# A change to a kernel

A Trainium2 kernel in raw Bass. Each change is traced through the code before it is run; then its result is given, and at the end why.

## The inputs

From the reference program:

~~~python
kernel_name = 'mk_flamingo_gated_d4_seqx_r8_3ce2c0'
~~~

The reference program's inputs, by name, type and shape:

~~~text
x: float32 [16, 128, 256]
fside_S2_0: float32 [128]
ctx_2048: float32 [16, 128, 256]
mask_BxS2_ik0: int32 [16, 128]
mask_BxSxS2_ff0: float32 [16, 128, 128]
g_xattn: float32 [4]
g_ffn: float32 [4]
L0_xattn_k: float32 [16, 256]
L0_ffn_gate_w: float32 [256, 32]
L0_ffn_w_gate: float32 [32, 256, 96]
L0_ffn_w_up: float32 [32, 256, 96]
L0_ffn_w_down: float32 [32, 96, 256]
L1_xattn_Wq: float32 [256, 256]
L1_xattn_bq: float32 [256]
L1_xattn_Wk: float32 [256, 256]
L1_xattn_bk: float32 [256]
L1_xattn_Wv: float32 [256, 256]
L1_xattn_bv: float32 [256]
L1_xattn_Wo: float32 [256, 256]
L1_xattn_bo: float32 [256]
L1_xattn_ln_gamma: float32 [256]
L1_xattn_ln_beta: float32 [256]
L1_xattn_residual_scale: float32 []
L1_ffn_W_gate: float32 [16, 256]
L1_ffn_W_qkv: float32 [768, 256]
L2_xattn_wq: float32 [256, 2048]
L2_xattn_wk: float32 [256, 512]
L2_xattn_wv: float32 [256, 512]
L2_xattn_wo: float32 [2048, 256]
L2_xattn_wk_ctx: float32 [256, 512]
L2_xattn_wv_ctx: float32 [256, 512]
L2_xattn_q_norm_w: float32 [128]
L2_xattn_k_norm_w: float32 [128]
L2_ffn_gate_w: float32 [1024, 256]
L2_ffn_gate_b: float32 [1024]
L2_ffn_val_w: float32 [1024, 256]
L2_ffn_val_b: float32 [1024]
L2_ffn_out_w: float32 [256, 1024]
L2_ffn_out_b: float32 [256]
L3_xattn_wq: float32 [256, 256]
L3_xattn_bq: float32 [256]
L3_xattn_wk: float32 [256, 256]
L3_xattn_bk: float32 [256]
L3_xattn_wv: float32 [256, 256]
L3_xattn_bv: float32 [256]
L3_xattn_wo: float32 [256, 256]
L3_xattn_bo: float32 [256]
L3_ffn_w12: float32 [8, 256, 256]
L3_ffn_w3: float32 [8, 256, 128]
L3_ffn_router_w: float32 [8, 256]
L3_ffn_expert_bias: float32 [8]
L3_ffn_sw1: float32 [1024, 256]
L3_ffn_sw2: float32 [1024, 256]
L3_ffn_sw3: float32 [256, 1024]
~~~

## The kernel

This version passes the check below. Parts that the changes do not touch are left out, as marked.

~~~python
from contextlib import ExitStack
import concourse.bass as bass
import numpy as np
from concourse import mybir
ALU = mybir.AluOpType
ACT = mybir.ActivationFunctionType
AX = mybir.AxisListType
F32 = mybir.dt.float32
BF16 = mybir.dt.bfloat16
I32 = mybir.dt.int32
U16 = mybir.dt.uint16
B, P, C = 16, 128, 256
KC = C // P
NH, HD = 16, 16
# ... lines 15 to 22 left out
class Chain:
# ... lines 24 to 28 left out
    def __call__(self, ins):
        self.n += 1
        ins.then_inc(self.sem, 1)
# ... lines 32 to 58 left out
def after(eng, sem, v):
    if not (isinstance(v, int) and v <= 0):
        eng.wait_ge(sem, v)
class Phase:
    def __init__(self, nc, name):
        self.nc, self.name, self.ctx, self.sems = nc, name, ExitStack(), []
# ... lines 65 to 75 left out
    def sb(self, name, shape, dt=F32):
        return self.ctx.enter_context(self.nc.sbuf_tensor(f"{self.name}_{name}", shape, dt))
    def ps(self, name, dt=F32):
        cols = 512 if dt == F32 else 1024
        return self.ctx.enter_context(self.nc.psum_tensor(f"{self.name}_{name}", [P, cols], dt))
    def block(self):
        return self.ctx.enter_context(self.nc.Block())
class Norm:
    def __init__(self, ph, G, ps):
        self.G, self.ps = G, ps
        self.stat_steps, self.stats_ready, self.rstd_steps, self.xn_ready, self.xT_ps, self.xT_ready = (
            ph.sem(n) for n in ("stat_steps", "stats_ready", "rstd_steps", "xn_ready", "xT_ps", "xT_ready"))
# ... lines 88 to 105 left out
    def normalise(self, dve, b, p):
        dve.wait_ge(self.rstd_steps, 2 * b + 2)
        if self.ps is not None:
            after(dve, self.xT_ps, b - 1)
        dve.tensor_scalar(self.xn[p][:], self.G["x_all"][:, b, :], self.mv[p][:, 0:1], self.rstd[p][:, 0:1],
                          ALU.subtract, ALU.mult).then_inc(self.xn_ready, 1)
# ... lines 112 to 121 left out
    def scalar(self, act, b, p):
        act.wait_ge(self.xT_ps, b + 1)
        act.activation(self.xT[p][:].rearrange("p k t -> p (k t)"), self.ps[:, 0:C],
                       ACT.Copy).then_inc(self.xT_ready, 1)
# ... lines 126 to 149 left out
def phase_hyena(nc, D, G):
    HG, HI = 16, 8
    with Phase(nc, "hyena") as ph:
# ... lines 153 to 157 left out
        with Phase(nc, "hyA") as pa:
# ... lines 159 to 161 left out
            ctx = [pa.sb(f"ctx{i}", [P, C]) for i in range(2)]
# ... lines 163 to 167 left out
            const_in, gmat_ready, m1_ready, skip_ps, evac, added = (
                pa.sem(n) for n in ("const_in", "gmat_ready", "m1_ready", "skip_ps", "evac", "added"))
# ... lines 170 to 172 left out
            def _(sp):
                sp.dma_start(blockones[:], D["c_blockones"]).then_inc(const_in, 16)
                sp.dma_start(biascol[:], D["fside_S2_0"].rearrange("(p a) -> p a", a=1)).then_inc(const_in, 16)
                for p in range(2):
                    sp.dma_start(ctx[p][:], D["ctx_2048"][p]).then_inc(ctx_in[p], 16)
# ... lines 178 to 180 left out
                with sp.Fori(0, B // 2 - 1) as i:
                    for p in range(2):
                        sp.wait_ge(added, 2 * i + p + 1)
                        sp.wait_ge(nm.xT_ps, 2 * i + p + 1)
                        sp.dma_start(ctx[p][:], D["ctx_2048"][2 * i + 2 + p]).then_inc(ctx_in[p], 16)
# ... lines 186 to 191 left out
            def _(dve):
                dve.wait_ge(const_in, 32)
                dve.tensor_scalar(gmat[:], blockones[:], biascol[:, 0:1], None, ALU.mult).then_inc(gmat_ready, 1)
                def body(b, p):
# ... lines 196 to 198 left out
                    dve.tensor_tensor(m1[p][:], xn[p][:], ctx[p][:], ALU.mult).then_inc(m1_ready, 1)
                    dve.wait_ge(skip_ps, b + 1)
                    dve.tensor_tensor(skip[p][:], pD[:, p * C:(p + 1) * C], ctx[p][:], ALU.mult).then_inc(added, 1)
                    dve.wait_ge(added, b + 1)
# ... lines 203 to 325 left out
        with Phase(nc, "hyC") as pc:
            slot = [pc.sb(f"slot{i}", [P, KC, P]) for i in range(2)]
            pB = [pc.ps(f"pB{i}") for i in range(2)]
            copied, back_ps, added = (pc.sem(n) for n in ("copied", "back_ps", "added"))
            block = pc.block()
            @block.scalar
            def _(act):
                def turn(i, p, first):
# ... lines 334 to 336 left out
                    act.activation(slot[p][:], aT[:, :, bass.ds(b * P, P)], ACT.Copy).then_inc(copied, 1)
# ... lines 338 to 343 left out
            def _(pe):
                def turn(i, p, first):
                    b = 2 * i + p
                    pe.wait_ge(copied, b + 1)
                    if not first:
                        pe.wait_ge(added, b - 1)
# ... lines 350 to 358 left out
            def _(dve):
                with dve.Fori(0, B // 2) as i:
                    for p in range(2):
                        b = 2 * i + p
                        dve.wait_ge(back_ps, b + 1)
                        dve.scalar_tensor_tensor(x_all[:, b, :], pB[p][:, 0:C], tg[:, 0:1], x_all[:, b, :],
                                                 ALU.mult, ALU.add).then_inc(added, 1)
class LaneSums:
# ... lines 367 to 369 left out
        self.D, self.G = D, G
# ... lines 371 to 390 left out
    def finish(self, dve):
        dve.wait_ge(self.summed, B + 1)
        dve.tensor_copy(self.G["lane_sums"][0:self.ROWS, :], self.part[0][:, 0:1])
# ... lines 394 to 397 left out
        self.G, self.ps = G, ps
# ... lines 399 to 431 left out
def gated_mlp(nc, G, name, gate, w_gate, w_up, w_down, hidden, chunk, weights, loaded, lanes=None):
# ... lines 433 to 435 left out
    with Phase(nc, name) as ph:
# ... lines 437 to 445 left out
        (xT_ready, gu_ps, silu_done, hid_done, hidw_done, hT_ps, hT_ready, down_done, out_ps, added) = (
            ph.sem(n) for n in ("xT_ready", "gu_ps", "silu_done", "hid_done", "hidw_done", "hT_ps", "hT_ready",
# ... lines 448 to 464 left out
        def _(pool):
            def copy(b, p):
                pool.tensor_copy(xT[p][:], G["xnT"][:, :, bass.ds(b * P, P)]).then_inc(xT_ready, 1)
# ... lines 468 to 484 left out
        def _(pe):
            for s in loaded:
                pe.wait_ge(*s)
            def up(b, p, c, q, old):
                if c == 0:
                    pe.wait_ge(xT_ready, b + 1)
# ... lines 491 to 508 left out
            def down(b, p, c, q):
                pe.wait_ge(hT_ready, q + 1)
                if c == 0 and not (isinstance(b, int) and b < 2):
                    pe.wait_ge(added, b - 1)
# ... lines 513 to 528 left out
        def _(act):
# ... lines 530 to 536 left out
            def evacuate(c, q, old):
                act.wait_ge(hT_ps, q + 1)
                if old:
                    act.wait_ge(down_done, q - 1)
                act.activation(hT[c % 2][:].rearrange("p k t -> p (k t)"), pT[c % 2][:, 0:chunk],
                               ACT.Copy).then_inc(hT_ready, 1)
# ... lines 543 to 545 left out
        def _(dve):
            def finish(b, p):
                dve.wait_ge(down_done, b * NC + NC)
                x = G["x_all"][:, b, :]
                dve.scalar_tensor_tensor(x, pO[p][:, 0:C], G["tg"][:, gate:gate + 1], x,
                                         ALU.mult, ALU.add).then_inc(added, 1)
# ... lines 552 to 572 left out
def phase_gating0(nc, D, G):
    NE, TOPK = 32, 8
    CAP = 2 * (B * P * TOPK // NE)
    with Phase(nc, "gate0") as ph:
        pT, pL, pR = ph.ps("pT"), ph.ps("pL"), ph.ps("pR")
        nm = Norm(ph, G, pT)
        probs, replaced = ph.sb("probs", [P, B, NE]), ph.sb("replaced", [P, B, NE])
        mask, maskb = ph.sb("mask", [P, B, NE]), ph.sb("maskb", [P, B, NE], BF16)
        before, beforeb = ph.sb("before", [P, B, NE]), ph.sb("beforeb", [P, B, NE], BF16)
        top = ph.sb("top", [P, B, 8])
        red, rec = ph.sb("red", [P, B]), ph.sb("rec", [P, B])
        lower = ph.sb("lower", [P, P], BF16)
        onesb = ph.sb("onesb", [P, P], BF16)
        const_in, logits, steps, exp_done, masks, ranks = (
            ph.sem(n) for n in ("const_in", "logits", "steps", "exp_done", "masks", "ranks"))
# ... lines 588 to 597 left out
        def _(pe):
            pe.wait_ge(*G["loaded"]["small"])
            pe.wait_ge(const_in, 32)
            def turn(b, p):
                pe.wait_ge(nm.xT_ready, b + 1)
# ... lines 603 to 612 left out
        def _(act):
# ... lines 614 to 626 left out
            act.activation(probs[:], probs[:], ACT.Exp).then_inc(exp_done, 1)
        @block.vector
        def _(dve):
# ... lines 630 to 636 left out
            dve.wait_ge(exp_done, 1)
# ... lines 638 to 659 left out
    def __init__(self, ph, G, ps_q, ps_k, k_tiles=4):
        self.G, self.ps_q, self.ps_k, self.kt = G, ps_q, ps_k, k_tiles
# ... lines 662 to 686 left out
        last = pe.matmul(out, lhsT=xT[:, k, :], rhs=w[:, k, cols], start=(k == 0), stop=(k == KC - 1))
    return last
def phase_l1_attention(nc, D, G):
    W = G["W"]
    with Phase(nc, "l1x") as ph:
        pT, pQK, pV, pTq, pTk = (ph.ps(n) for n in ("pT", "pQK", "pV", "pTq", "pTk"))
        pS = [ph.ps("pS0"), ph.ps("pS1")]
        pO = ph.ps("pO")
        nm = Norm(ph, G, pT)
# ... lines 696 to 700 left out
        den, rec = ph.sb("den", [P, NH]), ph.sb("rec", [P, NH])
# ... lines 702 to 710 left out
        (mask_in, consts, cT_ready, qkv_ps, v_ready, sc_ps, clipped, exp_done, pv_done, den_steps, att_ready,
         attT_ps, attT_ready, out_ps, delta_ready, stats1, stats2, rstd2, zed_ready, tail_pool) = (
            ph.sem(n) for n in ("mask_in", "consts", "cT_ready", "qkv_ps", "v_ready", "sc_ps", "clipped", "exp_done",
# ... lines 714 to 745 left out
        def _(pe):
# ... lines 747 to 750 left out
            def qkv(b, p):
                pe.wait_ge(nm.xT_ready, b + 1)
# ... lines 753 to 767 left out
            def values(b, p, s):
                pe.wait_ge(exp_done, 4 * b + s + 1)
                if s == 0:
                    after(pe, att_ready, b)
                for m in range(4):
                    h = 4 * m + s
                    last = pe.matmul(pO[:, h * (HD + 1):(h + 1) * (HD + 1)], lhsT=ex[s % 2][:, m, :],
                                     rhs=v[p][:, h, :], start=True, stop=True)
                last.then_inc(pv_done, 1)
            def turn_out(b, p):
                pe.wait_ge(att_ready, b + 1)
                pe.wait_ge(nm.xT_ready, min(b + 3, B) if isinstance(b, int) else b + 3)
# ... lines 780 to 782 left out
            def out(b, p):
                pe.wait_ge(attT_ready, b + 1)
                pe.wait_ge(v_ready, min(b + 3, B) if isinstance(b, int) else b + 3)
                project(pe, pV[:, C:2 * C], attT, W["L1_xattn_Wo"]).then_inc(out_ps, 1)
# ... lines 787 to 792 left out
        def _(act):
            def exp(b, p, s):
                act.wait_ge(clipped, 4 * b + s + 1)
                after(act, pv_done, 4 * b + s - 1)
                act.activation(ex[s % 2][:].rearrange("p m t -> p (m t)"), sc[s % 2][:],
                               ACT.Exp).then_inc(exp_done, 1)
# ... lines 799 to 809 left out
        def _(dve):
# ... lines 811 to 840 left out
            def divide(b, p):
                o = pO[:, 0:NH * (HD + 1)].rearrange("p (h d) -> p h d", h=NH)
                dve.wait_ge(pv_done, 4 * b + 4)
                dve.tensor_scalar(den[:], o[:, :, HD:HD + 1].rearrange("p h d -> p (h d)"), 1.0 + 1e-8, None,
                                  ALU.mult).then_inc(den_steps, 1)
                dve.wait_ge(den_steps, 2 * b + 1)
                dve.reciprocal(rec[:], den[:]).then_inc(den_steps, 1)
                dve.wait_ge(den_steps, 2 * b + 2)
                after(dve, attT_ps, b)
                dve.tensor_tensor(heads(att[:]), o[:, :, 0:HD], bc(rec[:], HD), ALU.mult).then_inc(att_ready, 1)
            def out(b, p):
                dve.wait_ge(out_ps, b + 1)
# ... lines 853 to 869 left out
class HeadSoftmax:
    def __init__(self, ph, G, tq, pS, pP, pO, mask_id, mask_of, v_of, k_of):
        self.G, self.tq, self.pS, self.pP, self.pO = G, tq, pS, pP, pO
        self.mask_id, self.mask_of, self.v_of, self.k_of = mask_id, mask_of, v_of, k_of
        self.sc_ps, self.max_ready, self.exp_done, self.pT_ps, self.pT_ready, self.pv_done, self.norm_steps, self.normalised = (
            ph.sem(n) for n in ("sc_ps", "max_ready", "exp_done", "pT_ps", "pT_ready", "pv_done", "norm_steps",
                                "normalised"))
        self.negmax = [ph.sb(f"negmax{i}", [P, 4]) for i in range(2)]
        self.ex = [ph.sb(f"ex{i}", [P, 4, P]) for i in range(2)]
        self.exT = [ph.sb(f"exT{i}", [P, 4, P]) for i in range(2)]
        self.sums = [ph.sb(f"sums{i}", [P, 4, 4]) for i in range(2)]
        self.rec = ph.sb("rec", [P, NH])
# ... lines 882 to 892 left out
    def turn(self, pe, b, p, s):
        pe.wait_ge(self.exp_done, 4 * b + s + 1)
# ... lines 895 to 897 left out
        last.then_inc(self.pT_ps, 1)
    def values(self, pe, b, p, s):
        pe.wait_ge(self.pT_ready, 4 * b + s + 1)
        if s == 0:
            after(pe, self.normalised, b)
        for m in range(4):
            h = 4 * m + s
            last = pe.matmul(self.pO[:, h * HD:(h + 1) * HD], lhsT=self.exT[s % 2][:, m, :], rhs=self.v_of(p, h),
                             start=True, stop=True)
        last.then_inc(self.pv_done, 1)
# ... lines 908 to 914 left out
    def exp(self, act, b, p, s):
# ... lines 916 to 919 left out
        for m in range(4):
            ins = act.activation(self.ex[s % 2][:, m, :], self.pS[s % 2][:, m * P:(m + 1) * P], ACT.Exp,
                                 bias=self.negmax[s % 2][:, m:m + 1], accum_out=self.sums[p][:, m, s:s + 1])
        ins.then_inc(self.exp_done, 1)
# ... lines 924 to 930 left out
    def evacuate(self, dve, b, p, s):
        dve.wait_ge(self.pT_ps, 4 * b + s + 1)
        after(dve, self.pv_done, 4 * b + s - 1)
        dve.tensor_copy(self.exT[s % 2][:].rearrange("p m t -> p (m t)"), self.pP[:]).then_inc(self.pT_ready, 1)
# ... lines 935 to 940 left out
    def normalise(self, dve, out, b, p):
        dve.wait_ge(self.exp_done, 4 * b + 4)
        dve.reciprocal(self.rec[:], self.sums[p][:].rearrange("p m s -> p (m s)")).then_inc(self.norm_steps, 1)
        dve.wait_ge(self.pv_done, 4 * b + 4)
        dve.wait_ge(self.norm_steps, b + 1)
        dve.tensor_tensor(heads(out), heads(self.pO[:, 0:C]), bc(self.rec[:], HD),
                          ALU.mult).then_inc(self.normalised, 1)
def phase_l1_ffn(nc, D, G):
    W = G["W"]
    with Phase(nc, "l1f") as ph:
        pT, pQK, pV, pTq = (ph.ps(n) for n in ("pT", "pQK", "pV", "pTq"))
        pS = [ph.ps("pS0"), ph.ps("pS1")]
        pP, pO = ph.ps("pP"), ph.ps("pO")
        nm = Norm(ph, G, pT)
# ... lines 955 to 963 left out
        const_in, qkv_ps, gate_neg, gate_exp, steps, qkv_read, added = (
            ph.sem(n) for n in ("const_in", "qkv_ps", "gate_neg", "gate_exp", "steps", "qkv_read", "added"))
# ... lines 966 to 980 left out
        def _(pe):
# ... lines 982 to 989 left out
            def qkv(b, p):
                pe.wait_ge(nm.xT_ready, b + 1)
# ... lines 992 to 996 left out
        def _(act):
            def gate(b, p):
                act.wait_ge(gate_neg, b + 1)
                act.activation(g[:], pV[:, C:C + NH], ACT.Exp, bias=one[:, 0:1],
                               accum_out=total[:, 0:1]).then_inc(gate_exp, 1)
# ... lines 1002 to 1004 left out
        def _(dve):
# ... lines 1006 to 1036 left out
            def divide(b, p):
                sm.normalise(dve, att[:], b, p)
                dve.wait_ge(sm.normalised, b + 1)
                x = G["x_all"][:, b, :]
                dve.scalar_tensor_tensor(x, att[:], G["tg"][:, 5:6], x, ALU.mult, ALU.add).then_inc(added, 1)
            pipeline(dve, order, {"stats": lambda b, p: nm.vector(dve, b, p),
                                  "normalise": lambda b, p: nm.normalise(dve, b, p), "qkv": gate, "pick": pick,
                                  "rows": rows, "divide": divide,
                                  "ternary": lambda b, p: ternary.vector(dve, b, p), **sm.vector_steps(dve)})
def phase_l3_attention(nc, D, G):
    W = G["W"]
    with Phase(nc, "l3x") as ph:
        pT, pQK, pO, pTq, pTk = (ph.ps(n) for n in ("pT", "pQK", "pO", "pTq", "pTk"))
        pS = [ph.ps("pS0"), ph.ps("pS1")]
        pP = ph.ps("pP")
        nm = Norm(ph, G, None)
# ... lines 1053 to 1055 left out
        mask = [ph.sb(f"mask{i}", [P, P]) for i in range(2)]
        qwT = {n: ph.sb(f"w{n}T", [P, KC, C], BF16) for n in "qo"}
        sw = {n: ph.sb(f"sw{n}", [P, C]) for n in "qo"}
        bias = {n: ph.sb(f"b{n}", [P, C]) for n in "qo"}
# ... lines 1060 to 1069 left out
        (wsteps, w_ps, w_read, cT_ready, xq_ps, xqT_ready, kv_read, qkv_ps, q_steps, aq_ps, aqT_ready,
         out_ps, out_read, out_steps, added) = (
            ph.sem(n) for n in ("wsteps", "w_ps", "w_read", "cT_ready", "xq_ps", "xqT_ready", "kv_read", "qkv_ps",
                                "q_steps", "aq_ps", "aqT_ready", "out_ps", "out_read", "out_steps", "added"))
        mask_in = [ph.sem(f"mask_in{i}") for i in range(2)]
        sm = HeadSoftmax(ph, G, tq, pS, pP, pO, G["ident"],
                         lambda p: mask[p][:].unsqueeze(1).to_broadcast([P, 4, P]),
                         lambda p, h: v[p][:, h * HD:(h + 1) * HD], lambda p, m: tq.kT[p][:, m, :])
        order = (("stats", 0), ("xq", 1), ("S1", 2), ("P0", 2), ("quantA", 3), ("normalise", 0), ("S2", 2), ("P1", 2),
                 ("aq", 3), ("V0", 2), ("quantX", 0), ("qkv", 1), ("S3", 2), ("P2", 2), ("rows", 1), ("V1", 2),
                 ("P3", 2), ("turn", 1), ("out", 3), ("V2", 2), ("S0", 1), ("V3", 2), ("divide", 2))
        block = ph.block()
        @block.sync
        def _(sp):
            for p in range(2):
                sp.dma_start(mask[p][:], D["mask_BxSxS2_ff0"][p]).then_inc(mask_in[p], 16)
            with sp.Fori(0, B // 2 - 1) as i:
                for p in range(2):
                    sp.wait_ge(sm.sc_ps, 4 * (2 * i + p + 1))
                    sp.dma_start(mask[p][:], D["mask_BxSxS2_ff0"][2 * i + 2 + p]).then_inc(mask_in[p], 16)
        @block.gpsimd
        def _(pool):
            def stats(b, p):
                nm.pool(pool, b, p)
                if not (isinstance(b, int) and b < 2):
# ... lines 1095 to 1098 left out
        def _(pe):
            for j, n in enumerate("qo"):
                pe.wait_ge(wsteps, 12 * j + 10)
                for ko in range(KC):
                    for ki in range(KC):
                        last = pe.transpose(pTb[:, (2 * ko + ki) * P:(2 * ko + ki + 1) * P],
                                            wq8[:, ko, ki * P:(ki + 1) * P], G["identb"][:])
                last.then_inc(w_ps, 1)
                for ko in range(KC):
                    pe.wait_ge(wsteps, 12 * j + 11 + ko)
                    pe.matmul(pQK[:, ko * P:(ko + 1) * P], lhsT=scale_cols[:], rhs=G["ident"][:], start=True,
                              stop=True).then_inc(w_ps, 1)
                pe.wait_ge(w_read, 2 * j + 2)
            def latest(b):
                return min(b + 3, B) if isinstance(b, int) else b + 3
            def turn_x(b, p):
# ... lines 1115 to 1117 left out
                for k in range(KC):
                    last = pe.transpose(pTb[:, k * P:(k + 1) * P], qx.q[:, k * P:(k + 1) * P], G["identb"][:])
                last.then_inc(xq_ps, 1)
            def turn_a(b, p):
# ... lines 1122 to 1124 left out
                for k in range(KC):
                    last = pe.transpose(pTb[:, C + k * P:C + (k + 1) * P], qa.q[:, k * P:(k + 1) * P], G["identb"][:])
# ... lines 1127 to 1135 left out
            def out(b, p):
                pe.wait_ge(aqT_ready, b + 1)
                pe.wait_ge(kv_read, latest(b))
                project(pe, pT[:, C:2 * C], aqT, qwT["o"]).then_inc(out_ps, 1)
# ... lines 1140 to 1145 left out
        def _(act):
# ... lines 1147 to 1150 left out
            def turn_a(b, p):
                act.wait_ge(aq_ps, b + 1)
                after(act, out_ps, b)
# ... lines 1154 to 1157 left out
        def _(dve):
# ... lines 1159 to 1161 left out
            for j, n in enumerate("qo"):
# ... lines 1163 to 1166 left out
                ch(dve.reciprocal(winv[:], wamax[:]))
# ... lines 1168 to 1180 left out
                dve.tensor_scalar(bias[n][:], W[f"L3_b{n}"][:, 0, :], {"q": 0.25, "o": 1.0}[n], None, ALU.mult)
# ... lines 1182 to 1187 left out
            def rows(b, p):
# ... lines 1189 to 1194 left out
                if not (isinstance(b, int) and b < 2):
# ... lines 1196 to 1198 left out
                dve.tensor_tensor(tq.q[:, :, 0:HD], heads(qpre[:]), heads(bias["q"][:]), ALU.add
                                  ).then_inc(tq.rows_ready, 1)
            def out(b, p):
                dve.wait_ge(out_ps, b + 1)
# ... lines 1203 to 1206 left out
                dve.tensor_tensor(outp[:], outp[:], bias["o"][:], ALU.add).then_inc(out_steps, 1)
                dve.wait_ge(out_steps, 2 * b + 2)
                x = G["x_all"][:, b, :]
                dve.scalar_tensor_tensor(x, outp[:], G["tg"][:, 3:4], x, ALU.mult, ALU.add).then_inc(added, 1)
            pipeline(dve, order, {**sm.vector_steps(dve), "stats": lambda b, p: nm.vector(dve, b, p),
                                  "normalise": lambda b, p: nm.normalise(dve, b, p), "quantX": quant_x,
                                  "quantA": quant_a, "rows": rows,
                                  "out": out, "divide": lambda b, p: sm.normalise(dve, att[:], b, p)})
class Quant:
    def __init__(self, ph, G, name, n, floor, peak_floor=None):
        self.G, self.floor, self.peak_floor = G, floor, peak_floor
# ... lines 1218 to 1222 left out
    def rounded(self, dve, b, x, x_ready, x_count=1, p=0):
# ... lines 1224 to 1233 left out
        dve.reciprocal(self.inv[:], step[:]).then_inc(self.steps, 1)
# ... lines 1235 to 1240 left out
def phase_l2_attention(nc, D, G):
    W, x_all = G["W"], G["x_all"]
    D4 = 4 * P
    with Phase(nc, "l2x") as ph:
        pT, pQ, pTq, pOT = (ph.ps(n) for n in ("pT", "pQ", "pTq", "pOT"))
        pS, pP = [ph.ps("pS0"), ph.ps("pS1")], [ph.ps("pP0"), ph.ps("pP1")]
        nm = Norm(ph, G, pT)
# ... lines 1248 to 1251 left out
        cos_q, sin_q, cos_k, sin_k = (ph.sb(n, [P, P]) for n in ("cos_q", "sin_q", "cos_k", "sin_k"))
        cos, sin, wrow = ph.sb("cos", [P, P]), ph.sb("sin", [P, P]), ph.sb("wrow", [P, 2, P])
        mask = ph.sb("mask", [P, 2, 2, P], BF16)
        square = [ph.sb(f"square{i}", [P, 4, P]) for i in range(2)]
        ssq = [ph.sb(f"ssq{i}", [P, 4]) for i in range(2)]
        rms_q = [ph.sb(f"rms_q{i}", [P, 4]) for i in range(4)]
        rms_k = [ph.sb(f"rms_k{i}", [P, 4]) for i in range(2)]
# ... lines 1259 to 1268 stand in the diff
                 "rec_ready", "prob_ready", "pT_ps", "pT_read_a", "pT_read_v", "ot_ps", "ot_read", "out_ps", "added")
        S = {n: ph.sem(n) for n in names}
        spare = G["spare"]
        block = ph.block()
        def run(eng, prepare0, slot, finish):
            prepare0()
            for g in range(4):
                slot(0, 0, g, False)
            with eng.Fori(0, B // 2 - 1) as i:
                for g in range(4):
                    slot(2 * i + 1, 1, g, False)
                for g in range(4):
                    slot(2 * i + 2, 0, g, False)
            for g in range(4):
                slot(B - 1, 1, g, True)
            finish()
        @block.sync
        def _(sp):
            for dst, src in ((cos[:], D["c_cos"]), (sin[:], D["c_sin"]), (mask[:].bitcast(U16), D["c_mask2"]),
                             (wrow[:, 0, :], D["L2_q_norm"].partition_broadcast(P)),
# ... lines 1289 to 1294 stand in the diff
            if u == 1:
                return W["l2_wkc"], slice(None)
            return W["l2_wq"], slice((u - 2) * D4, (u - 1) * D4)
        @block.tensor
        def _(pe):
            pe.wait_ge(*G["loaded"]["l2"])
            pe.wait_ge(S["const_in"], 96)
            def proj(b, p, u):
                U = 6 * b + u
                after(pe, S["sq_done"], U)
                after(pe, S["mul_done"], U)
                if u == 0:
                    pe.wait_ge(nm.xT_ready, b + 1)
                    pe.wait_ge(cT_sem, b + 1)
                w, cols = unit_w(u)
                project(pe, pQ[:], cT[p] if u == 1 else nm.xT[p], w, cols).then_inc(S["proj_ps"], 1)
            cT_sem = S["cT_ready"]
            def trans(b, p, u):
                U = 6 * b + u
                if u < 2:
                    pe.wait_ge(S["krows_ready"], 2 * b + u + 1)
                    src = krows
                else:
                    pe.wait_ge(S["add_done"], 5 * b + u)
                    src = rows[u % 2]
                after(pe, S["turn_read"], U)
                for h in range(4):
                    last = pe.transpose(pTq[:, h * P:(h + 1) * P], src[:, h, :], G["ident"][:])
                last.then_inc(S["turned"], 1)
# ... lines 1324 to 1416 stand in the diff
                ins.then_inc(S["sq_done"], 1)
            def evacuate(b, p, u):
                act.wait_ge(S["turned"], 6 * b + u + 1)
                t = pTq[:].rearrange("p (h k) -> p h k", h=4)
                dst = qT[u % 2][:] if u >= 2 else kT[p][:, :, 1 - u, :]
                act.activation(dst, t, ACT.Copy).then_inc(S["turn_read"], 1)
# ... lines 1423 to 1477 stand in the diff
                U = 6 * b + u
                r = rms_k[u] if u < 2 else rms_q[u - 2]
                pool.wait_ge(S["sq_done"], U + 1)
                pool.tensor_tensor(r[:], ssq[u % 2][:], eps128[:], ALU.add).then_inc(S["rms_steps"], 1)
                pool.wait_ge(S["rms_steps"], 2 * U + 1)
                pool.tensor_tensor(r[:], r[:], G["minus_half"][:, 0:4], ALU.pow).then_inc(S["rms_steps"], 1)
                if u != 1:
                    pool.wait_ge(S["mul_done"], U + 1)
                    pool.tensor_tensor(rows[u % 2][:], part[u % 2][0][:], part[u % 2][1][:],
                                       ALU.add).then_inc(S["add_done"], 1)
            def ctx(b, p):
                pool.tensor_copy(cT[p][:], G["ctxT"][:, :, bass.ds(b * P, P)]).then_inc(S["cT_ready"], 1)
            def prepare0():
                ctx(0, 0)
                nm.pool(pool, 0, 0)
                for u in range(4):
                    unit(0, 0, u)
            def slot(b, p, g, last):
                if g == 0 and not last:
                    nm.pool(pool, b + 1, 1 - p)
# ... lines 1498 to 1508 stand in the diff
            dve.wait_ge(S["const_in"], 96)
            H = P // 2
            for j, (c, s) in enumerate(((cos_q, sin_q), (cos_k, sin_k))):
                dve.tensor_tensor(c[:], cos[:], wrow[:, j, :], ALU.mult)
                dve.tensor_tensor(s[:, 0:H], sin[:, 0:H], wrow[:, j, H:P], ALU.mult)
                dve.tensor_tensor(s[:, H:P], sin[:, H:P], wrow[:, j, 0:H], ALU.mult).then_inc(S["tables"], 1)
            dve.wait_ge(S["tables"], 2)
            def wide(t):
                return t.unsqueeze(1).to_broadcast([P, 4, t.shape[1]])
            def mul(b, p, u):
                U = 6 * b + u
                q = pQ[:].rearrange("p (h d) -> p h d", h=4)
                dve.wait_ge(S["sq_done"], U + 1)
                if u == 1:
                    dve.tensor_tensor(part[1][0][:], q, wide(wrow[:, 1, :]), ALU.mult).then_inc(S["mul_done"], 1)
                    return
                c, s = (cos_k, sin_k) if u == 0 else (cos_q, sin_q)
                a, r = part[u % 2]
                dve.tensor_tensor(a[:], q, wide(c[:]), ALU.mult)
                dve.tensor_tensor(r[:, :, 0:H], q[:, :, H:P], wide(s[:, 0:H]), ALU.mult)
                dve.tensor_tensor(r[:, :, H:P], q[:, :, 0:H], wide(s[:, H:P]), ALU.mult).then_inc(S["mul_done"], 1)
            def key_norm(b, p, u):
                if u == 0:
                    dve.wait_ge(S["add_done"], 5 * b + 1)
                    src = rows[0]
                else:
                    dve.wait_ge(S["rms_steps"], 2 * (6 * b + u) + 2)
                    dve.wait_ge(S["mul_done"], 6 * b + u + 1)
                    src = part[1][0]
                after(dve, S["turned"], 6 * b + (u if u else -4))
                dve.scalar_tensor_tensor(krows[:], src[:], float(np.sqrt(P)), bc(rms_k[u][:], P), ALU.mult,
                                         ALU.mult).then_inc(S["krows_ready"], 1)
            def maxima(b, g):
                N = 4 * b + g
                for j in range(2):
                    c = slice(2 * j, 2 * j + 2)
                    dve.wait_ge(S["sc_ps"], 2 * N + j + 1)
                    dve.tensor_reduce(negmax[:, c], pS[j][:].rearrange("p (h k) -> p h k", h=2), AX.X, ALU.max,
                                      negate=True).then_inc(S["max_steps"], 1)
                    dve.wait_ge(S["max_steps"], 2 * N + j + 1)
                    dve.tensor_tensor(nb[:, c], negmax[:, c], rms_q[g][:, c], ALU.mult).then_inc(S["nb_ready"], 1)
            def divide(b, g):
                N = 4 * b + g
# ... lines 1552 to 1602 stand in the diff
    HT = HID // P
    with Phase(nc, "l2f") as ph:
        pX, pH = ph.ps("pX", BF16), ph.ps("pH", BF16)
        pG = [ph.ps(f"pG{i}") for i in range(2)]
        pV = [ph.ps(f"pV{i}") for i in range(2)]
        pO = [ph.ps(f"pO{i}") for i in range(2)]
        nm = Norm(ph, G, None)
# ... lines 1610 to 1613 left out
        scale = [ph.sb(f"scale{i}", [P, 1]) for i in range(2)]
        step = [ph.sb(f"step{i}", [P, 2]) for i in range(2)]
        gate, val, hid = ph.sb("gate", [P, HID]), ph.sb("val", [P, HID]), ph.sb("hid", [P, HID])
        (const_in, bias_ready, xq_ps, xqT_ready, gv_ps, scaled, gate_ready, silu_done, val_ready, hid_done,
         hq_ps, hqT_ready, out_ps, out_scale, x_ready, added) = (
            ph.sem(n) for n in ("const_in", "bias_ready", "xq_ps", "xqT_ready", "gv_ps", "scaled", "gate_ready",
                                "silu_done", "val_ready", "hid_done", "hq_ps", "hqT_ready", "out_ps", "out_scale",
                                "x_ready", "added"))
        order = (("stats", 0), ("xq", 1), ("GV0", 1), ("hq", 2), ("normalise", 0), ("GV1", 1), ("quantX", 0),
# ... lines 1623 to 1635 left out
        def _(pe):
            def turn_x(b, p):
                pe.wait_ge(qx.ready, b + 1)
                after(pe, xqT_ready, b)
                for k in range(KC):
                    last = pe.transpose(pX[:, k * P:(k + 1) * P], qx.q[:, k * P:(k + 1) * P], G["identb"][:])
# ... lines 1642 to 1648 left out
            def turn_h(b, p):
                pe.wait_ge(qh.ready, b + 1)
                after(pe, hqT_ready, b)
                for t in range(HT):
                    last = pe.transpose(pH[:, t * P:(t + 1) * P], qh.q[:, t * P:(t + 1) * P], G["identb"][:])
                last.then_inc(hq_ps, 1)
            def out(b, p):
                pe.wait_ge(hqT_ready, b + 1)
                after(pe, added, b - 1)
# ... lines 1658 to 1660 left out
                last.then_inc(out_ps, 1)
# ... lines 1662 to 1664 left out
        def _(act):
            def turn_x(b, p):
                act.wait_ge(xq_ps, b + 1)
                if not (isinstance(b, int) and b < 2):
# ... lines 1669 to 1673 left out
            def turn_h(b, p):
                act.wait_ge(hq_ps, b + 1)
                after(act, out_ps, b)
                act.activation(hqT[:].rearrange("p k t -> p (k t)"), pH[:], ACT.Copy).then_inc(hqT_ready, 1)
            def quant_h(b, p):
                act.wait_ge(qh.steps, 4 * b + 4)
                after(act, hq_ps, b)
                act.activation(qh.q[:], qh.y[:], ACT.Copy, bias=-ROUND).then_inc(qh.ready, 1)
# ... lines 1682 to 1684 left out
        def _(dve):
# ... lines 1686 to 1708 left out
            def quant_h(b, p):
                after(dve, qh.ready, b)
                qh.rounded(dve, b, hid[:], hid_done, 2, p)
                dve.tensor_scalar(scale[p][:], qh.step[p][:], gam[:, 2:3], G["tg"][:, 6:7], ALU.mult,
                                  ALU.mult).then_inc(out_scale, 1)
            def add(b, p):
# ... lines 1715 to 1718 left out
                dve.wait_ge(out_ps, b + 1)
                dve.scalar_tensor_tensor(x, pO[p][:, 0:C], scale[p][:, 0:1], x, ALU.mult, ALU.add).then_inc(added, 1)
            pipeline(dve, order, {"stats": lambda b, p: nm.vector(dve, b, p),
                                  "normalise": lambda b, p: nm.normalise(dve, b, p),
# ... lines 1723 to 1726 left out
def phase_gating3(nc, D, G):
    NE = 8
    with Phase(nc, "gate3") as ph:
        pT, pL = ph.ps("pT"), ph.ps("pL")
        nm = Norm(ph, G, pT)
        bias = ph.sb("bias", [P, NE])
        score, pick = ph.sb("score", [P, B, NE]), ph.sb("pick", [P, B, NE])
        top, replaced = ph.sb("top", [P, B, 8]), ph.sb("replaced", [P, B, NE])
        red, rec = ph.sb("red", [P, B]), ph.sb("rec", [P, B])
        const_in, logits, steps, exp_done = (ph.sem(n) for n in ("const_in", "logits", "steps", "exp_done"))
# ... lines 1737 to 1742 left out
        def _(sp):
            sp.dma_start(bias[:], D["L3_expert_bias"].partition_broadcast(P)).then_inc(const_in, 16)
        @block.tensor
        def _(pe):
            def body(b, p):
                pe.wait_ge(nm.xT_ready, b + 1)
# ... lines 1749 to 1751 left out
        def _(act):
# ... lines 1753 to 1765 left out
            act.activation(score[:].rearrange("p b e -> p (b e)"), pL[:, 0:B * NE], ACT.Exp,
                           scale=-1.0).then_inc(exp_done, 1)
        @block.vector
        def _(dve):
# ... lines 1770 to 1772 left out
            dve.wait_ge(exp_done, 1)
            dve.wait_ge(const_in, 16)
            ch(dve.tensor_scalar(score[:], score[:], 1.0, None, ALU.add))
            ch(dve.reciprocal(score[:], score[:]))
            ch(dve.tensor_tensor(pick[:], score[:], bias[:].unsqueeze(1).to_broadcast([P, B, NE]), ALU.add))
# ... lines 1778 to 1786 left out
            ch(dve.reciprocal(rec[:], red[:]))
            dve.tensor_tensor(G["w_all"][:], score[:], bc(rec[:], NE), ALU.mult)
def program(nc, D, out):
    with ExitStack() as top:
        def sb(name, shape, dt=F32):
            return top.enter_context(nc.sbuf_tensor(name, shape, dt))
        G = {}
        G["x_all"] = sb("x_all", [P, B, C])
        G["ctxT"] = sb("ctxT", [P, KC, B * P])
        G["ident"], G["identb"] = sb("ident", [P, P]), sb("identb", [P, P], BF16)
# ... lines 1797 to 1963 left out
~~~

## The check

Each version is built for the chip and then run in the instruction-level simulator with its race detector on. The run must end, and the outputs must be finite and agree with the reference within bounds. A version can fail by a data race, a semaphore race, a deadlock, NaN or inf, wrong values, a read of memory that it has not written, or a refusal by the build. The simulator fills memory that was never written with NaN and refuses most reads of bytes that still belong to an earlier tile.

## Change 1, to the kernel above

~~~diff
--- before.py
+++ after.py
@@ -1259,10 +1259,11 @@
         part = [[ph.sb(f"part{i}{j}", [P, 4, P]) for j in range(2)] for i in range(2)]
         rows = [ph.sb(f"rows{i}", [P, 4, P]) for i in range(2)]
         krows = ph.sb("krows", [P, 4, P])
-        prob = ph.sb("prob", [P, 4, 2 * P])
+        prob = [ph.sb(f"prob{i}", [P, 4, 2 * P]) for i in range(2)]
         probT = ph.sb("probT", [P, 2, 4, P])
         oT = ph.sb("oT", [P, 4, P])
-        negmax, nb, sums, rec = (ph.sb(n, [P, 4]) for n in ("negmax", "nb", "sums", "rec"))
+        negmax, nb, rec = (ph.sb(n, [P, 4]) for n in ("negmax", "nb", "rec"))
+        sums = [ph.sb(f"sums{i}", [P, 4]) for i in range(2)]
         eps128 = ph.sb("eps128", [P, 4])
         names = ("const_in", "tables", "cT_ready", "proj_ps", "sq_done", "mul_done", "rms_steps", "add_done",
                  "krows_ready", "turned", "turn_read", "v_ps", "v_read", "sc_ps", "max_steps", "nb_ready", "exp_done",
@@ -1289,6 +1290,10 @@
                              (wrow[:, 1, :], D["L2_k_norm"].partition_broadcast(P)),
                              (eps128[:], D["c_eps128"])):
                 sp.dma_start(dst, src).then_inc(S["const_in"], 16)
+        def before(b, p, g, k):
+            return (b, p, g - k) if g >= k else (b - 1, 1 - p, g - k + 4)
+        def at_least(b, g, k):
+            return not isinstance(b, int) or 4 * b + g >= k
         def unit_w(u):
             if u == 0:
                 return W["l2_wk"], slice(None)
@@ -1324,93 +1329,100 @@
             def value_rows(b, p, which):
                 n = 2 * b + (1 - which)
                 after(pe, S["v_read"], n)
+                after(pe, S["ot_read"], 4 * b - which)
                 project(pe, pOT[:], (cT if which == 0 else nm.xT)[p], W["l2_wvc"] if which == 0 else W["l2_wv"]
                         ).then_inc(S["v_ps"], 1)
             def scores(b, p, g):
                 N = 4 * b + g
                 pe.wait_ge(S["turn_read"], 6 * b + g + 3)
+                after(pe, S["exp_done"], 2 * N)
                 for j in range(2):
-                    pe.matmul(pS[j][:], lhsT=G["identb"][:], rhs=mask[:].rearrange("p a b c -> p (a b c)"),
-                              start=True, stop=True)
+                    pe.matmul(pS[j][:].rearrange("p (h a k) -> p h a k", h=2, a=2)[:, :, 1, :], lhsT=G["identb"][:],
+                              rhs=mask[:, :, 1, :], start=True, stop=True)
                     for h in range(2):
                         last = pe.matmul(pS[j][:, h * 2 * P:(h + 1) * 2 * P], lhsT=qT[g % 2][:, 2 * j + h, :],
                                          rhs=kT[p][:, g, :, :].rearrange("p a k -> p (a k)"), start=False, stop=True,
                                          skip_group_check=True)
                     last.then_inc(S["sc_ps"], 1)
-            def values(b, p, g):
+            def values(b, p, g, n_rows):
                 N = 4 * b + g
                 pe.wait_ge(S["pT_read_a"], N + 1)
                 pe.wait_ge(S["pT_read_v"], N + 1)
-                final = isinstance(b, int) and b == B - 1
-                pe.wait_ge(S["v_read"], 2 * b + (2 if g < 2 or final else g + 1))
+                pe.wait_ge(S["v_read"], n_rows)
                 for a in range(2):
                     last = pe.matmul(pOT[:], lhsT=v[p][:, a, g * P:(g + 1) * P],
                                      rhs=probT[:, a, :, :].rearrange("p h t -> p (h t)"), start=(a == 0),
                                      stop=(a == 1))
                 last.then_inc(S["ot_ps"], 1)
-            def output(b, g):
+            def output(b, p, g):
                 pe.wait_ge(S["ot_read"], 4 * b + g + 1)
+                after(pe, S["added"], 4 * b + g)
                 for h in range(4):
                     last = pe.matmul(pT[:, C:2 * C], lhsT=oT[:, h, :], rhs=W["l2_wo"][:, 4 * g + h, :],
                                      start=(h == 0), stop=(h == 3))
                 last.then_inc(S["out_ps"], 1)
-            def turn_probs(b, g):
+            def turn_probs(b, p, g):
                 for j in range(2):
                     pe.wait_ge(S["prob_ready"], 2 * (4 * b + g) + j + 1)
                     for h in range(2):
                         for a in range(2):
                             last = pe.transpose(pP[j][:, (2 * h + a) * P:(2 * h + a + 1) * P],
-                                                prob[:, 2 * j + h, a * P:(a + 1) * P], G["ident"][:])
+                                                prob[g % 2][:, 2 * j + h, a * P:(a + 1) * P], G["ident"][:])
                     last.then_inc(S["pT_ps"], 1)
             def prepare0():
                 nm.tensor(pe, 0, 0)
                 proj(0, 0, 0)
+                proj(0, 0, 1)
+                trans(0, 0, 0)
                 value_rows(0, 0, 1)
-                trans(0, 0, 0)
-                proj(0, 0, 1)
-                value_rows(0, 0, 0)
+                proj(0, 0, 2)
                 trans(0, 0, 1)
-                proj(0, 0, 2)
+                proj(0, 0, 3)
                 trans(0, 0, 2)
-                proj(0, 0, 3)
             def slot(b, p, g, last):
-                first = isinstance(b, int) and b == 0 and g == 0
                 scores(b, p, g)
-                if not first:
-                    values(b if g else b - 1, p if g else 1 - p, (g - 1) % 4)
+                if at_least(b, g, 1):
+                    turn_probs(*before(b, p, g, 1))
+                if g == 2:
+                    trans(b, p, 5)
                 if g < 2:
                     proj(b, p, g + 4)
                 elif not last:
-                    if g == 2:
-                        proj(b + 1, 1 - p, 0)
-                    else:
-                        proj(b + 1, 1 - p, 2)
-                if not first:
-                    output(b if g else b - 1, (g - 1) % 4)
-                if g < 3:
+                    proj(b + 1, 1 - p, 1 if g == 2 else 3)
+                if at_least(b, g, 2):
+                    if g == 1 and not last:
+                        pe.wait_ge(nm.xT_ready, b + 2)
+                    output(*before(b, p, g, 2))
+                if g >= 2 and not last:
+                    trans(b + 1, 1 - p, g - 2)
+                if at_least(b, g, 1):
+                    values(*before(b, p, g, 1), 2 * b + (1 if g == 0 else 2))
+                if g < 2:
                     trans(b, p, g + 3)
-                elif not last:
-                    trans(b + 1, 1 - p, 1)
-                turn_probs(b, g)
+                if g == 0:
+                    value_rows(b, p, 0)
                 if not last:
                     if g == 0:
+                        after(pe, S["added"], 4 * b - 1)
                         nm.tensor(pe, b + 1, 1 - p)
+                    if g == 1:
+                        proj(b + 1, 1 - p, 0)
                     if g == 2:
+                        proj(b + 1, 1 - p, 2)
+                    if g == 3:
+                        trans(b + 1, 1 - p, 2)
                         value_rows(b + 1, 1 - p, 1)
-                        trans(b + 1, 1 - p, 0)
-                        proj(b + 1, 1 - p, 1)
-                    if g == 3:
-                        value_rows(b + 1, 1 - p, 0)
-                        trans(b + 1, 1 - p, 2)
-                        proj(b + 1, 1 - p, 3)
             def finish():
-                values(B - 1, 1, 3)
-                output(B - 1, 3)
+                turn_probs(B - 1, 1, 3)
+                output(B - 1, 1, 2)
+                values(B - 1, 1, 3, 2 * B)
+                output(B - 1, 1, 3)
             run(pe, prepare0, slot, finish)
         @block.scalar
         def _(act):
             def squares(b, p, u):
                 act.wait_ge(S["proj_ps"], 6 * b + u + 1)
+                after(act, S["rms_steps"], 2 * (6 * b + u) - 3)
                 for h in range(4):
                     ins = act.activation(square[u % 2][:, h, :], pQ[:, h * P:(h + 1) * P], ACT.Square,
                                          accum_out=ssq[u % 2][:, h:h + 1])
@@ -1423,55 +1435,66 @@
             def value_rows(b, p, which):
                 act.wait_ge(S["v_ps"], 2 * b + (1 - which) + 1)
                 act.activation(v[p][:, which, :], pOT[:], ACT.Copy).then_inc(S["v_read"], 1)
-            def exps(b, g):
+            def exps(b, g, j):
                 N = 4 * b + g
-                for j in range(2):
-                    act.wait_ge(S["nb_ready"], 2 * N + j + 1)
-                    for h in (2 * j, 2 * j + 1):
-                        ins = act.activation(prob[:, h, :], pS[j][:, (h % 2) * 2 * P:(h % 2 + 1) * 2 * P], ACT.Exp,
-                                             scale=rms_q[g][:, h:h + 1], bias=nb[:, h:h + 1],
-                                             accum_out=sums[:, h:h + 1])
-                    ins.then_inc(S["exp_done"], 1)
-            def values(b, g):
+                act.wait_ge(S["nb_ready"], 2 * N + j + 1)
+                after(act, S["pT_ps"], 2 * N - 2)
+                for h in (2 * j, 2 * j + 1):
+                    ins = act.activation(prob[g % 2][:, h, :], pS[j][:, (h % 2) * 2 * P:(h % 2 + 1) * 2 * P], ACT.Exp,
+                                         scale=rms_q[g][:, h:h + 1], bias=nb[:, h:h + 1],
+                                         accum_out=sums[g % 2][:, h:h + 1])
+                ins.then_inc(S["exp_done"], 1)
+            def values(b, p, g):
                 act.wait_ge(S["ot_ps"], 4 * b + g + 1)
+                after(act, S["out_ps"], 4 * b + g)
                 act.activation(oT[:].rearrange("p h t -> p (h t)"), pOT[:], ACT.Copy).then_inc(S["ot_read"], 1)
-            def probs(b, g):
+            def probs(b, p, g):
                 act.wait_ge(S["pT_ps"], 2 * (4 * b + g) + 1)
                 act.activation(probT[:, :, 0:2, :], pP[0][:].rearrange("p (h a t) -> p a h t", h=2, a=2),
                                ACT.Copy).then_inc(S["pT_read_a"], 1)
             def prepare0():
                 nm.scalar(act, 0, 0)
                 squares(0, 0, 0)
+                squares(0, 0, 1)
+                evacuate(0, 0, 0)
                 value_rows(0, 0, 1)
-                evacuate(0, 0, 0)
-                squares(0, 0, 1)
-                value_rows(0, 0, 0)
+                squares(0, 0, 2)
                 evacuate(0, 0, 1)
-                squares(0, 0, 2)
+                squares(0, 0, 3)
                 evacuate(0, 0, 2)
-                squares(0, 0, 3)
             def slot(b, p, g, last):
-                first = isinstance(b, int) and b == 0 and g == 0
-                exps(b, g)
-                if not first:
-                    values(b if g else b - 1, (g - 1) % 4)
+                exps(b, g, 0)
+                if at_least(b, g, 1):
+                    probs(*before(b, p, g, 1))
+                exps(b, g, 1)
+                if g == 2:
+                    evacuate(b, p, 5)
                 if g < 2:
                     squares(b, p, g + 4)
                 elif not last:
-                    squares(b + 1, 1 - p, 0 if g == 2 else 2)
-                if g < 3:
+                    squares(b + 1, 1 - p, 1 if g == 2 else 3)
+                if g >= 2 and not last:
+                    evacuate(b + 1, 1 - p, g - 2)
+                if at_least(b, g, 1):
+                    values(*before(b, p, g, 1))
+                if g < 2:
                     evacuate(b, p, g + 3)
-                elif not last:
-                    evacuate(b + 1, 1 - p, 1)
-                probs(b, g)
+                if g == 0:
+                    value_rows(b, p, 0)
                 if not last:
                     if g == 0:
                         nm.scalar(act, b + 1, 1 - p)
-                    if g >= 2:
-                        value_rows(b + 1, 1 - p, 3 - g)
-                        evacuate(b + 1, 1 - p, 0 if g == 2 else 2)
-                        squares(b + 1, 1 - p, 1 if g == 2 else 3)
-            run(act, prepare0, slot, lambda: values(B - 1, 3))
+                    if g == 1:
+                        squares(b + 1, 1 - p, 0)
+                    if g == 2:
+                        squares(b + 1, 1 - p, 2)
+                    if g == 3:
+                        evacuate(b + 1, 1 - p, 2)
+                        value_rows(b + 1, 1 - p, 1)
+            def finish():
+                probs(B - 1, 1, 3)
+                values(B - 1, 1, 3)
+            run(act, prepare0, slot, finish)
         @block.gpsimd
         def _(pool):
             def unit(b, p, u):
@@ -1498,11 +1521,13 @@
                 if g < 2:
                     unit(b, p, g + 4)
                 elif not last:
-                    unit(b + 1, 1 - p, 0 if g == 2 else 2)
-                if g == 1 and not last:
-                    ctx(b + 1, 1 - p)
-                if g >= 2 and not last:
                     unit(b + 1, 1 - p, 1 if g == 2 else 3)
+                if not last:
+                    if g == 1:
+                        ctx(b + 1, 1 - p)
+                        unit(b + 1, 1 - p, 0)
+                    if g == 2:
+                        unit(b + 1, 1 - p, 2)
             run(pool, prepare0, slot, lambda: None)
         @block.vector
         def _(dve):
@@ -1552,51 +1577,57 @@
                 for j in range(2):
                     c = slice(2 * j, 2 * j + 2)
                     dve.wait_ge(S["exp_done"], 2 * N + j + 1)
-                    dve.reciprocal(rec[:, c], sums[:, c]).then_inc(S["rec_ready"], 1)
+                    dve.reciprocal(rec[:, c], sums[g % 2][:, c]).then_inc(S["rec_ready"], 1)
                     dve.wait_ge(S["rec_ready"], 2 * N + j + 1)
                     for h in (2 * j, 2 * j + 1):
-                        ins = dve.tensor_scalar(prob[:, h, :], prob[:, h, :], rec[:, h:h + 1], None, ALU.mult)
+                        ins = dve.tensor_scalar(prob[g % 2][:, h, :], prob[g % 2][:, h, :], rec[:, h:h + 1], None,
+                                                ALU.mult)
                     ins.then_inc(S["prob_ready"], 1)
-            def add_out(b, g):
+            def add_out(b, p, g):
                 dve.wait_ge(S["out_ps"], 4 * b + g + 1)
                 after(dve, S["added"], 4 * b + g)
                 x = x_all[:, b, :]
                 dve.scalar_tensor_tensor(x, pT[:, C:2 * C], G["tg"][:, 2:3], x, ALU.mult,
                                          ALU.add).then_inc(S["added"], 1)
-            def probs(b, g):
+            def probs(b, p, g):
                 dve.wait_ge(S["pT_ps"], 2 * (4 * b + g) + 2)
                 dve.tensor_copy(probT[:, :, 2:4, :], pP[1][:].rearrange("p (h a t) -> p a h t", h=2, a=2)
                                 ).then_inc(S["pT_read_v"], 1)
             def prepare0():
                 nm.front(dve, 0, 0)
                 mul(0, 0, 0)
+                mul(0, 0, 1)
                 key_norm(0, 0, 0)
-                mul(0, 0, 1)
                 key_norm(0, 0, 1)
                 mul(0, 0, 2)
                 mul(0, 0, 3)
             def slot(b, p, g, last):
-                first = isinstance(b, int) and b == 0 and g == 0
                 maxima(b, g)
                 if g == 0 and not last:
                     nm.vector(dve, b + 1, 1 - p)
+                if at_least(b, g, 1):
+                    probs(*before(b, p, g, 1))
+                if g >= 2 and not last:
+                    key_norm(b + 1, 1 - p, g - 2)
+                divide(b, g)
                 if g < 2:
                     mul(b, p, g + 4)
                 elif not last:
-                    mul(b + 1, 1 - p, 0 if g == 2 else 2)
-                if not first:
-                    add_out(b if g else b - 1, (g - 1) % 4)
-                divide(b, g)
-                if g == 0 and not last:
-                    nm.normalise(dve, b + 1, 1 - p)
-                if g == 2 and not last:
-                    key_norm(b + 1, 1 - p, 0)
-                probs(b, g)
-                if g >= 2 and not last:
                     mul(b + 1, 1 - p, 1 if g == 2 else 3)
-                if g == 2 and not last:
-                    key_norm(b + 1, 1 - p, 1)
-            run(dve, prepare0, slot, lambda: add_out(B - 1, 3))
+                if at_least(b, g, 2):
+                    add_out(*before(b, p, g, 2))
+                if not last:
+                    if g == 0:
+                        nm.normalise(dve, b + 1, 1 - p)
+                    if g == 1:
+                        mul(b + 1, 1 - p, 0)
+                    if g == 2:
+                        mul(b + 1, 1 - p, 2)
+            def finish():
+                probs(B - 1, 1, 3)
+                add_out(B - 1, 1, 2)
+                add_out(B - 1, 1, 3)
+            run(dve, prepare0, slot, finish)
 def phase_l2_ffn(nc, D, G):
     W, gam = G["W"], G["w_mean"]
     HID = 1024
~~~

### Trace

1. Hunks in order.
- Buffers: `prob` and `sums` become pairs indexed by g % 2, which adds 4 KiB plus a few bytes per partition.
- Helpers: `before` and `at_least` are new.
- PE: `value_rows` gains a wait on ot_read. `scores` gains a wait on exp_done, and its mask matmul covers only the a=1 columns of pS. `values` takes `n_rows`, and `output` waits on added. prepare0, slot and finish are reordered.
- ScalarE: `squares` waits on rms_steps. `exps` is split by j and waits on pT_ps. `values` waits on out_ps. The order is new.
- Pool: the units are regrouped.
- DVE: `divide`, `add_out` and `probs` are re-indexed, and the order is new.

2. Do unit numbers still match counts? Per block, PE proj in slots 0..3 is 4 | 5,0' | 1',2' | 3' (a prime means the next block).
- ScalarE squares: 4 | 5,0' | 1',2' | 3'. Pool units: 4 | 5,0' | 1',2' | 3'. DVE mul: 4 | 5,0' | 1',2' | 3'.
- PE trans: 3 | 4 | 5,0' | 1',2'. ScalarE evacuate is the same.
- prepare0 gives proj 0..3 and trans 0..2 on every side.
- Waits such as `6 * b + u + 1` therefore name the intended increment.

3. Do `before` and `at_least` hold at the ends? Slot (0,0) skips both old stages; (0,1) runs stage N-1=0 only; (0,2) runs values of 1 and output of 0. In the loop with b=1, g=0, `before(...,2)` gives (0,0,2), index 2=4-2. The last slot N=63 handles values of 62 and output of 61; finish does 62 and 63. Nothing is skipped or repeated.

4. Accumulation in pS. `start=True` on the a=1 columns clears the written bits of the whole 2 KiB bank, as the Trainium skill's PSUM page states. The key matmul with `start=False` then overwrites a=0, where bits are clear, and adds on a=1, where the mask was written. The second h uses disjoint columns and has no start. The output [P,2,P] and rhs `mask[:, :, 1, :]` agree at 256 columns. The values are unchanged only if mask a=0 was zero. `kT[p][:, :, 1 - u, :]` puts context keys (u=1) at a=0 and own keys at a=1, which fits a causal mask with all of the context visible. `c_mask2` itself is not printed.

5. pS reuse. Turning the probabilities a slot later removes the old implicit order. `after(pe, S["exp_done"], 2 * N)` replaces it: at N=5 it wants 10, both halves of exps 4. That also protects `nb` and `negmax`, since maxima waits for sc_ps of 5.

6. prob and sums. exps(N) writes pair member N % 2, last used by N-2. `2 * N - 2` on pT_ps is the second increment of turn_probs(N-2), which itself waited for prob_ready, after divide read sums. At N=2 it asks 2. Covered for both j.

7. pP and probT. turn_probs(N-1) overwrites pP after PE values(N-2), which waited for pT_read_a and pT_read_v of N-1. The probs copies of N-1 wait for pT_ps from transposes that follow values(N-2) on PE, whose matmuls complete in order. Both buffers are protected.

8. pOT has two users. Slot (b,0): values(4b-1) follows output(4b-2), which waited for ot_read 4b-1, and waits for v_read 2b+1, i.e. row copy n=2b. value_rows(b,0) then waits for ot_read 4b. Slots 1..3 use v_read 2b+2. value_rows(b+1,1) at slot 3 waits for 4(b+1)-1=4b+3, the read of values(b,2). For b=0, -1 and 0 are skipped with nothing outstanding. Finish asks 2B=32, the total.

9. pT halves share one bank. Can nm.scalar on ScalarE meet an output matmul or add_out? nm.tensor waits for added 4b-1, matching output 4b-2 just issued. The next output, in slot 1, first waits for `nm.xT_ready, b + 2`. For b=0 no output exists in slot 1, and proj(1,0) there waits for xT_ready 2 before slot 2's output. Each output also waits for the previous add. No two engines overlap there.

10. part and rows. mul(U) overwrites part[u%2], read by pool unit U-2, yet the rms wait covers only that unit's first step. Is the add covered? For u=4,5,0',1', trans(U-2) stands before proj(U) on PE and waits for add_done; slot 2 has `trans(b, p, 5)` before proj 1' for exactly this. For u=2, key_norm(0) waited for add_done on DVE before mul 2. For u=3, the reader of `part[1][0]` is key_norm(1) on DVE, earlier in slot 3, and `divide` between it and mul 3' waits for `rec_ready`, raised by a DVE instruction issued after key_norm.

11. ssq, rms, qT, kT. `2 * U - 3` equals the first step of unit U-2, the reader of ssq. rms_q[0] is rewritten by unit 2' after squares 2' in slot 2, behind exps(b,0) on ScalarE; rms_q[1] likewise in slot 3. qT[0] is refilled by unit 4 after trans 4, which follows scores 0; unit 2' follows scores 2; qT[1] by unit 5 follows scores 1. kT[1-p] was last read by scores(b-1,3). v and cT are also a block apart, and ctx(b+1) follows unit 5.

12. Deadlock, slot 2. PE: scores, turn_probs(1), trans 5, proj 1', output 0, trans 0', values 1, proj 2'. ScalarE: exps0, probs, exps1, evacuate 5, squares 1', evacuate 0', values, squares 2'. DVE: maxima, probs, key_norm 0', divide, mul 1', add_out, mul 2'. key_norm 0' needs pool unit 0', whose mul 0' ended slot 1. trans 0' needs krows_ready from before divide. proj 2' needs mul 1'. Consistent.

13. Slot 3: key_norm 1' needs turned of 0' (slot 2) and unit 1' (mul 1' in slot 2); trans 2' needs mul 2' from slot 2. Slot 0: nm.tensor needs DVE normalise, after divide, mul 4 and add_out(4b-2), all fed by earlier PE work. The printed part of ScalarE nm.scalar follows in order. Parts of Norm are left out.

14. oT: ScalarE values(N-1) waits for out_ps N-1, and PE issues output(N-2) before values(N-1). Finish: output 62 precedes values 63, and output 63 waits for added 63 from add_out 62. The run drains.

15. prepare0: key_norm 1 waits for turned 1; trans 0 precedes value_rows and proj 2 on PE, and evacuate 0 precedes value_rows on ScalarE. squares 2 asks rms_steps 1. No cycle.

16. Space grows by about 4 KiB; the total cannot be formed from the printed lines. The new operands are SBUF tensors of the old shapes.

17. Every moved access examined has a closing wait. The riskiest is the rewrite of `part` and `rows` past a wait on only the first rms step, closed by the trans placed before the proj two units later, waiting on `S["add_done"]`. Residual doubts are the unseen mask half and the SBUF total. The forecast is a pass.

Verdict before the run: it passes the check (chance of passing: 84 in 100).

### Result

The version passed the check. It also gave the right result on a Trainium2 chip.

## Why change 1 passed

A near version failed with a data race:

~~~text
RaceCondition: Single-core race (core 0)
WRITE(l2x_ssq1) without proper synchronization with prior op READ(l2x_ssq1) which is Pool instruction #434, but this WRITE is only synchronized with Pool instructions through #433.
Prior Instruction I-6986 :  PL TensorTensor wait:S[l2x_sq_done]>=8 out=[dt.float32@l2x_rms_k1_set:[[4, 128], [1, 4]]] in=[dt.float32@l2x_ssq1_set:[[4, 128], [1, 4]], dt.float32@l2x_eps128_set:[[4, 128], [1, 4]]] op=AluOpType.add  update:S[l2x_rms_steps]++1
[cut]
~~~

From that version to this one:

~~~diff
--- before.py
+++ after.py
@@ -1330,5 +1330,5 @@
                 n = 2 * b + (1 - which)
                 after(pe, S["v_read"], n)
-                after(pe, S["ot_read"], 4 * b)
+                after(pe, S["ot_read"], 4 * b - which)
                 project(pe, pOT[:], (cT if which == 0 else nm.xT)[p], W["l2_wvc"] if which == 0 else W["l2_wv"]
                         ).then_inc(S["v_ps"], 1)
@@ -1423,4 +1423,5 @@
             def squares(b, p, u):
                 act.wait_ge(S["proj_ps"], 6 * b + u + 1)
+                after(act, S["rms_steps"], 2 * (6 * b + u) - 3)
                 for h in range(4):
                     ins = act.activation(square[u % 2][:, h, :], pQ[:, h * P:(h + 1) * P], ACT.Square,
~~~

The easiest break is `ssq[1]`. Unit 1 of a block fills it, Pool's first step of that unit reads it, and `squares` of unit 3 overwrites it.

The kernel before the change protected it indirectly. Its PE queue had `trans(b + 1, 1 - p, 1)` before `proj(b + 1, 1 - p, 3)`. That transpose waited for `krows_ready`, and `key_norm` had waited for unit 1's `rms_steps`. The new slot 3 issues the projection first, so `proj_ps` no longer implies Pool's read.

The added `after(act, S["rms_steps"], 2 * (6 * b + u) - 3)` states the order directly. For b=1, u=3 it asks 15, which is unit 7's first step, 2*7+1.

The near run lacked it. Its message shows the Pool read waiting for `sq_done` >= 8, so U=7, and the write ordered only through the previous Pool instruction. The writer is likely `squares` of U=9. The new prepare0 keeps trans 1 before proj 3, so b=0 was covered.

The deciding rule, from the message: an overwrite must be ordered after the prior read.

The other hunk concerns `value_rows(b + 1, 1 - p, 1)`. The old wait, 4b+4, needs the read of `values` (b,3), issued only in the next slot, which by the code hangs. Subtracting `which` asks 4b+3.

The trace in hindsight. Step 11 decided it: "`2 * U - 3` equals the first step of unit U-2, the reader of ssq". Step 8's 4b+3 closes the other repaired wait. Step 17 ranked the rewrite of `part` and `rows` as riskiest and did not say that in slot 3 the `rms_steps` wait is the only order left for `ssq[1]`. The closing line it names covers units 4, 5, 0' and 1'; step 10 itself gives `key_norm` for units 2 and 3. Step 4 rested on the unprinted contents of `c_mask2` and step 13 on left-out Norm lines. The passing result settles the a=0 mask half for these inputs, and the SBUF total.

To carry over. When a software pipeline is reordered so that a projection is issued before a transpose it used to follow, check each small side buffer (here `ssq`) for a reader that was ordered only through that transpose, and count the replacement wait. Check also that no added wait names an increment that itself needs work issued behind that wait on its engine.
